# A change to a kernel

A Trainium2 kernel in Tile. Each change is traced through the code before it is run; then its result is given, and at the end why.

## The inputs

From the reference program:

~~~python
kernel_name = 'mk_gps_d2_gnn_r8_799b79'
~~~

The reference program's inputs, by name, type and shape:

~~~text
x: float32 [1250, 1024]
src: int32 [21250]
dst: int32 [21250]
L0_gnn_W: float32 [1024, 1024]
L0_gnn_b: float32 [1024]
L0_mix_Wq: float32 [1024, 1024]
L0_mix_bq: float32 [1024]
L0_mix_Wk: float32 [1024, 1024]
L0_mix_bk: float32 [1024]
L0_mix_Wv: float32 [1024, 1024]
L0_mix_bv: float32 [1024]
L0_mix_Wo: float32 [1024, 1024]
L0_mix_bo: float32 [1024]
L0_mix_projection: float32 [16, 256, 64]
L0_ffn_router_gate: float32 [1024, 8]
L0_ffn_gate_w: float32 [8, 1024, 512]
L0_ffn_up_w: float32 [8, 1024, 512]
L0_ffn_down_w: float32 [8, 512, 1024]
L1_gnn_W_self0: float32 [1024, 1024]
L1_gnn_W_neigh0: float32 [1024, 1024]
L1_gnn_b0: float32 [1024]
L1_gnn_W_self1: float32 [1024, 1024]
L1_gnn_W_neigh1: float32 [1024, 1024]
L1_gnn_b1: float32 [1024]
L1_mix_Wq: float32 [1024, 1024]
L1_mix_bq: float32 [1024]
L1_mix_Wk: float32 [1024, 1024]
L1_mix_bk: float32 [1024]
L1_mix_Wv: float32 [1024, 1024]
L1_mix_bv: float32 [1024]
L1_mix_Wo: float32 [1024, 1024]
L1_mix_bo: float32 [1024]
L1_mix_P: float32 [16, 64, 64]
L1_ffn_w12: float32 [8, 512, 1024]
L1_ffn_w3: float32 [8, 1024, 256]
L1_ffn_gate_w: float32 [8, 1024]
~~~

## The kernel

This version passes the check below. Parts that the changes do not touch are left out, as marked.

~~~python
from contextlib import ExitStack
from itertools import islice
from types import SimpleNamespace
import concourse.bass as bass
import concourse.tile as tile
from concourse import mybir
from concourse.masks import make_identity
from concourse._compat import with_exitstack
F32 = mybir.dt.float32
F32R = mybir.dt.float32r
F16 = mybir.dt.float16
BF16 = mybir.dt.bfloat16
I32 = mybir.dt.int32
U32 = mybir.dt.uint32
AF = mybir.ActivationFunctionType
OP = mybir.AluOpType
AX = mybir.AxisListType
PSUM = bass.MemoryType.PSUM
DRAM = bass.MemoryType.DRAM
P = 128
N = 1250
D = 1024
KB = D // P
T = 10
TS = [min(P, N - P * t) for t in range(T)]
TOK = [slice(P * t, P * t + TS[t]) for t in range(T)]
CHUNKS = [(0, 418), (418, 416), (834, 416)]
GROUPS = [(0, 4), (4, 8), (8, 10)]
NE = 21250
EC = NE // P
EB = 8
ADJ_D = P * 12210
HEADS = 16
F0 = 256
E = 8
I0 = 512
H1 = 256
CAP = 391
SLOTS = 392
WIDTHS = [248, 296, 344, SLOTS]
B = 32
NI = 13
NG = 4
ROWS = NI * B
WAVES = [(0, 4), (4, 8), (8, 10)]
BLOCKS = 10
UC = 4
NU = 12
COLS = NU * UC
WIDTHS1 = [128, 192, 256, 320, 384, 448, 512]
COUNTS = [P * (c + 1) for c in range(UC)]
LN_EPS = 1e-5
EXACT = 4096.0
@with_exitstack
def tile_gps(ctx: ExitStack, tc: tile.TileContext, a: dict, out: bass.AP):
    nc = tc.nc
    const = ctx.enter_context(tc.tile_pool(name="const", bufs=1))
    e = SimpleNamespace(
        wpool=ctx.enter_context(tc.tile_pool(name="weights", bufs=3)),
        small=ctx.enter_context(tc.tile_pool(name="small", bufs=3)),
        psum=ctx.enter_context(tc.tile_pool(name="psum", bufs=8, space=PSUM)))
    dram = ctx.enter_context(tc.tile_pool(name="dram", bufs=1, space=DRAM))
    ctx.enter_context(nc.allow_low_precision(reason="0/1 matrices are exact in bf16, edge counts in float32r"))
    e.ident = const.tile([P, P], F32, name="ident")
    make_identity(nc, e.ident)
    e.eps_t = const.tile([P, 1], F32, name="eps_t")
    nc.vector.memset(e.eps_t, LN_EPS)
    e.iota8 = const.tile([P, T, E], F32, name="iota8")
    nc.gpsimd.iota(e.iota8, pattern=[[0, T], [1, E]], base=0, channel_multiplier=0,
                   allow_small_or_imprecise_dtypes=True)
    e.ones_r = const.tile([P, P], F32R, name="ones_r")
    nc.vector.tensor_scalar(e.ones_r, e.ident, 0.0, 1.0, op0=OP.mult, op1=OP.add)
    e.ones = e.ones_r.bitcast(F32)
    e.dinv = const.tile([P, T], F32, name="dinv")
    e.minv = const.tile([P, T], F32, name="minv")
    e.many = const.tile([1, 1], I32, name="many")
    e.x1n_d = dram.tile([N + 1, D], F32, name="x1n_d")
    e.y_d = dram.tile([E * ROWS + 1, D], F32, name="y_d")
    e.slot_of = const.tile([P, T, 2], I32, name="slot_of")
    e.wts = const.tile([P, T, 2], F32, name="wts")
    e.adj_d = [dram.tile([ADJ_D, 1], F32, name=f"adj{i}_d") for i in range(2)]
    e.key_d = dram.tile([EC + 1, P], F32, name="key_d")
    e.x3n_d = dram.tile([N, D], F32, name="x3n_d")
    e.res_d = [dram.tile([N, D], F32, name=f"res{i}_d") for i in range(4)]
# ... lines 85 to 88 left out
def network(tc: tile.TileContext, a: dict, out: bass.AP, env: SimpleNamespace, exact: bool):
    nc = tc.nc
    wpool, small, psum = env.wpool, env.small, env.psum
    ident, eps_t, iota8 = env.ident, env.eps_t, env.iota8
    dinv, minv = env.dinv, env.minv
    x1n_d, adj_d, key_d = env.x1n_d, env.adj_d, env.key_d
    AGG = F32 if exact else F32R
    turn = [0]
    def evac(dst, src):
        turn[0] += 1
        if turn[0] % 2:
            nc.scalar.copy(dst, src)
        else:
            nc.vector.tensor_copy(dst, src)
    def bank(name):
        return psum.tile([P, 512], F32, name=name, tag="bank")
    def load_w(src, c0, name, rows=D, queue=None):
        w = wpool.tile([P, rows // P, 512], F32, name=name, tag="w")
        (queue or nc.sync).dma_start(w, src[:, c0:c0 + 512].rearrange("(k p) f -> p k f", p=P))
        return w
    def bcast(pool, src, c0, n, name, **kw):
        b = pool.tile([P, n], F32, name=name, **kw)
        nc.sync.dma_start(b, bass.AP(tensor=src.tensor, offset=src.offset + c0, ap=[[0, P], [1, n]]))
        return b
    def layernorm(dst, x, ts, last_on_act=False):
        st = small.tile([P, 2, 6], F32, name="st")
        for j in range(2):
            nc.vector.bn_stats(st[:ts, j, :], x[:, j * 512:(j + 1) * 512])
        mv = small.tile([P, 2], F32, name="mv")
        nc.vector.bn_aggr(mv[:ts], st[:ts].rearrange("p a b -> p (a b)"))
        sd = small.tile([P, 1], F32, name="sd")
        nc.scalar.activation(sd[:ts], mv[:ts, 1:2], AF.Sqrt, bias=eps_t[:ts])
        rs = small.tile([P, 1], F32, name="rs")
        nc.vector.reciprocal(rs[:ts], sd[:ts])
        if last_on_act:
            mm = small.tile([P, 1], F32, name="mm")
            nc.vector.tensor_scalar(mm[:ts], mv[:ts, 0:1], -1.0, None, op0=OP.mult)
            nc.scalar.activation(dst, x, AF.Identity, bias=mm[:ts])
            return nc.scalar.activation(dst, dst, AF.Copy, scale=rs[:ts])
        return nc.vector.tensor_scalar(dst, x, mv[:ts, 0:1], rs[:ts], op0=OP.subtract, op1=OP.mult)
    def transpose_rows(dst, src, t, nblk):
        ts = TS[t]
        for b0 in range(0, nblk, 4):
            pt = bank("pt")
            for b in range(4):
                nc.tensor.transpose(pt[:, b * P:b * P + ts], src[:, (b0 + b) * P:(b0 + b + 1) * P], ident[:ts, :ts])
            evac(dst[:, b0:b0 + 4, TOK[t]], pt.rearrange("p (b q) -> p b q", b=4)[:, :, :ts])
    def rows_of(xT, t, w, name, nk=KB, cols=512):
        pr = bank(name)
        for k in range(nk):
            nc.tensor.matmul(pr[:TS[t], :cols], xT[:, k, TOK[t]], w[:, k, :], start=(k == 0), stop=(k == nk - 1))
        return pr
    def parts_of(pool, shape, name):
        return [pool.tile(shape, AGG, name=name + half) for half in (("",) if exact else ("_hi", "_lo"))]
    def split(parts, src, scale=None):
        if scale is None:
            nc.scalar.copy(parts[0], src)
        else:
            nc.scalar.activation(parts[0], src, AF.Copy, scale=scale)
        if not exact:
            if scale is None:
                nc.vector.tensor_sub(parts[1], src, parts[0].bitcast(F32))
            else:
                nc.vector.scalar_tensor_tensor(parts[1], src, scale, parts[0].bitcast(F32), op0=OP.mult,
                                               op1=OP.subtract)
    def residual(pool, i, t, cols, bias):
        xr = pool.tile([P, 512], F32, name="xr", bufs=3)
        nc.sync.dma_start(xr[:TS[t]], (a["x"] if i is None else env.res_d[i])[TOK[t], cols])
        nc.gpsimd.tensor_add(xr[:TS[t]], xr[:TS[t]], bias[:TS[t]])
        return xr
    def by_width(n, widths, work):
        if len(widths) == 1:
            return work(widths[0])
        m = len(widths) // 2
        with tc.If(n <= widths[m - 1]) as cmp:
            by_width(n, widths[:m], work)
        with cmp.Else():
            by_width(n, widths[m:], work)
    s_x0 = ExitStack()
    xT = s_x0.enter_context(tc.tile_pool(name="x0T", bufs=1)).tile([P, KB, N], F32, name="x0T")
    w0 = load_w(a["L0_mix_Wk"], 0, "wk", queue=nc.scalar), load_w(a["L0_mix_Wv"], 0, "wv", queue=nc.scalar)
    def first_rows(lnp, t):
        ts = TS[t]
        xt = lnp.tile([P, D], F32, name="xt")
        nc.sync.dma_start(xt[:ts], a["x"][TOK[t], :])
        xn = lnp.tile([P, D], F32, name="xn")
        layernorm(xn[:ts], xt[:ts], ts)
        transpose_rows(xT, xn[:ts], t, KB)
    def edge_keys(edp, ew, enp):
        ezero = enp.tile([P, 407], F32, name="ezero")
# ... lines 179 to 183 left out
        for j, name in enumerate(("src", "dst")):
            ei = enp.tile([P, EC + 1], I32, name=name + "_i")
# ... lines 186 to 191 left out
            ef = enp.tile([P, EC + 1], F32, name=name + "_f")
            nc.vector.tensor_copy(ef, ei)
            ends.append(ef)
        key = edp.tile([P, EC + 1], F32, name="key")
        nc.vector.scalar_tensor_tensor(key, ends[0], float(N), ends[1], op0=OP.mult, op1=OP.add)
        for c0 in range(0, EC + 1, P):
# ... lines 198 to 200 left out
            kt = ew.tile([P, P], F32, name="keyT")
# ... lines 202 to 204 left out
    def edge_blocks(edp, ew, key):
        spare = edp.tile([P, 1], F32, name="spare")
        nc.gpsimd.iota(spare, pattern=[[0, 1]], base=N * N, channel_multiplier=1, allow_small_or_imprecise_dtypes=True)
        weight = edp.tile([P, P], F32, name="weight")
# ... lines 209 to 211 left out
        cnt = edp.tile([P, EC + 1], F32, name="cnt")
        dup = edp.tile([P, EC + 1], F32, name="dup")
        cell = edp.tile([P, EC + 1], I32, name="cell")
        for b0 in range(0, EC + 1, EB):
            n = min(EB, EC + 1 - b0)
            bs = slice(b0, b0 + n)
            row = ew.tile([P, EB, P], F32, name="keyrow")
            nc.sync.dma_start(row[:, :n, :].rearrange("p c q -> p (c q)"),
                              bass.AP(tensor=key_d.tensor, offset=key_d.offset + b0 * P, ap=[[0, P], [1, n * P]]))
            for c in range(n):
                e = b0 + c
                eq = ew.tile([P, P], BF16, name="eq")
# ... lines 224 to 226 left out
            off = ew.tile([P, EB], F32, name="off")[:, :n]
# ... lines 228 to 236 left out
    def normalized_heads(pool, w, b, dstT, before=lambda t: None):
        ready = None
        for t in range(T):
# ... lines 240 to 244 left out
            q = pool.tile([P, 512], F32, name="q")
            ready = q
            nc.vector.tensor_add(q[:ts], pr[:ts], b[:ts])
            sq = pool.tile([P, 512], F32, name="sq")
            nc.scalar.activation(sq[:ts], q[:ts], AF.Square)
            nr = small.tile([P, 8], F32, name="nr")
# ... lines 251 to 253 left out
            rn = small.tile([P, 8], F32, name="rn")
# ... lines 255 to 259 left out
    with tc.tile_pool(name="edges", bufs=1, side="right") as edp, \
            tc.tile_pool(name="mix0", bufs=1, side="right") as mp, \
            tc.tile_pool(name="mix0w", bufs=2, side="right") as mw:
        projT = mp.tile([P, HEADS // 2, F0], F32, name="projT")
        nc.scalar.dma_start(projT, a["L0_mix_projection"])
        kv = mp.tile([P, HEADS, 2, 65], F32, name="kv")
        with tc.tile_pool(name="mix0k", bufs=1, side="right") as kp, ExitStack() as s_edges:
            blocks = iter(())
            for half in range(2):
# ... lines 269 to 272 left out
                knT = kp.tile([P, 4, N], F32, name="knT")
                v = kp.tile([P, T, 8, 65], F32, name="v")
                nc.gpsimd.memset(v[:, :, :, 64:65], 1.0)
                if half == 0:
                    with tc.tile_pool(name="ln0", bufs=2) as lnp:
# ... lines 278 to 288 left out
                def key_features(pair, j):
# ... lines 290 to 296 left out
                    for hh in range(2):
                        kf = kfs[2 * pair + hh, j] = kp.tile([P, 2, F0], F32, name=f"kf{hh}", bufs=6 + 2 * hh)
# ... lines 299 to 320 left out
                if half == 0 and not exact:
                    ew = s_edges.enter_context(tc.tile_pool(name="edgew", bufs=2))
                    with tc.tile_pool(name="ends", bufs=1) as enp:
                        blocks = edge_blocks(edp, ew, edge_keys(edp, ew, enp))
        attnT = s_at0.enter_context(tc.tile_pool(name="attn0T", bufs=1)).tile([P, KB, N], F32, name="attn0T")
        with tc.tile_pool(name="mix0q", bufs=1, side="right") as qp:
            for half in range(2):
                wq = load_w(a["L0_mix_Wq"], half * 512, "wq")
                bq = bcast(mw, a["L0_mix_bq"], half * 512, 512, "bqk")
                qnT = qp.tile([P, 4, N], F32, name="qnT")
# ... lines 331 to 333 left out
                def features(u):
# ... lines 335 to 337 left out
                    qf = feats[u] = qp.tile([P, 2, 2, 512], F32, name="qf", bufs=2)
# ... lines 339 to 346 left out
                def attend(u):
# ... lines 348 to 351 left out
                    if g == 0:
                        ats[pair] = qp.tile([P, T, P], F32, name="at", bufs=2)
                    at = ats[pair]
                    for hh in range(2):
# ... lines 356 to 361 left out
                        for i0, i1 in ([(0, 4)] if n == 512 else [(0, 1), (1, 2)]):
                            ts = TS[t0 + i0]
                            den = small.tile([P, 4], F32, name="den")
# ... lines 365 to 368 left out
                def turned(pair):
                    at = ats.pop(pair)
                    for t0, t1 in GROUPS:
                        pt = bank("pat")
                        for i, t in enumerate(range(t0, t1)):
                            nc.tensor.transpose(pt[:, i * P:i * P + TS[t]], at[:TS[t], t, :], ident[:TS[t], :TS[t]])
                        n = sum(TS[t0:t1])
                        nc.scalar.copy(attnT[:, half * 4 + pair, t0 * P:t0 * P + n], pt[:, :n])
# ... lines 377 to 387 left out
    adj = s_adj.enter_context(tc.tile_pool(name="adj", bufs=1, side="right")).tile([P, T, N], AGG, name="adj")
    with tc.tile_pool(name="wo0", bufs=1) as bp:
        tables = [d[0:N * N, :].rearrange("(s d) o -> s (d o)", d=N) for d in adj_d]
        most = bp.tile([P, T], F32, name="most")
        nc.vector.memset(most, 0.0)
        for s in range(T):
            for c0 in (0, N // 2):
                cols = slice(c0, c0 + N // 2)
                two = []
                for i in range(2):
                    two.append(bp.tile([P, N // 2], F32, name=f"table{i}", bufs=2))
# ... lines 399 to 410 left out
        if not exact:
            most1 = bp.tile([P, 1], F32, name="most1")
# ... lines 413 to 418 left out
    if not exact:
        with tc.tile_pool(name="deg", bufs=1) as dp:
            degs = dp.tile([2, N], F32, name="degs")
# ... lines 422 to 439 left out
    def loops(op):
        for s in range(T):
            own = adj[:TS[s], s, TOK[s]]
            nc.gpsimd.tensor_tensor(own, own.bitcast(F32), ident[:TS[s], :TS[s]], op=op)
    def aggregate(pa, by_node, parts, to, t0=None):
        for s in range(T):
            for i, part in enumerate(parts):
                edges = adj[:TS[s], s, to]
                feats = part[:TS[s], s, :] if by_node else part[:TS[s], s, t0]
                nc.tensor.matmul(pa, edges if by_node else feats, feats if by_node else edges,
                                 start=(s == 0 and i == 0), stop=(s == T - 1 and i == len(parts) - 1))
    def top2(pool, vals, nt):
        mx = pool.tile([P, nt, E], F32, name="mx")
        ix = pool.tile([P, nt, E], U32, name="ix")
# ... lines 454 to 456 left out
        ixf = pool.tile([P, nt, 2], F32, name="ixf")
        nc.vector.tensor_copy(ixf, ix[:, :, 0:2])
        oh = pool.tile([P, 2, nt, E], F32, name="oh")
# ... lines 460 to 463 left out
    def weigh(pool, oh, w, nt, name):
        g = pool.tile([P, nt, E], F32, name=name)
        g2 = pool.tile([P, nt, E], F32, name=name + "2")
        nc.vector.tensor_mul(g, oh[:, 0], w[:, :, 0:1].to_broadcast([P, nt, E]))
        nc.vector.tensor_mul(g2, oh[:, 1], w[:, :, 1:2].to_broadcast([P, nt, E]))
        nc.vector.tensor_add(g, g, g2)
        return g
    loops(OP.add)
    s_gcn, s_route, s_table = ExitStack(), ExitStack(), ExitStack()
    gp = s_gcn.enter_context(tc.tile_pool(name="gcn", bufs=1, side="right"))
    gw = s_gcn.enter_context(tc.tile_pool(name="gcnw", bufs=2, side="right"))
    def gcn_features(half):
        w = load_w(a["L0_gnn_W"], half * 512, "wgcn")
        b = bcast(gp, a["L0_gnn_b"], half * 512, 512, "bgcn")
        hn = parts_of(gp, [P, T, 512], "hn")
        for t in range(T):
            pr = rows_of(xT, t, w, "ph")
            split([h[:TS[t], t, :] for h in hn], pr[:TS[t]], dinv[:TS[t], t:t + 1])
        return hn, b
    def gcn_rows(t, hn, b, x, spread=False):
        pg = bank("pg")
        aggregate(pg[:TS[t]], True, hn, TOK[t])
        r = gw.tile([P, 512], F32, name="rgcn")
        nc.vector.scalar_tensor_tensor(r[:TS[t]], pg[:TS[t]], dinv[:TS[t], t:t + 1], b[:TS[t]],
                                       op0=OP.mult, op1=OP.add)
        if spread:
            nc.scalar.activation(r[:TS[t]], r[:TS[t]], AF.Relu)
            nc.gpsimd.tensor_add(x, r[:TS[t]], x)
        else:
            nc.vector.scalar_tensor_tensor(x, r[:TS[t]], 0.0, x, op0=OP.max, op1=OP.add)
    hn, b = gcn_features(0)
    for t in range(T):
        xr = gw.tile([P, 512], F32, name="xrg", bufs=3)
# ... lines 497 to 501 left out
    rp = s_route.enter_context(tc.tile_pool(name="route0", bufs=1))
    idx = rp.tile([P, E * NG], I32, name="idx")
    idx_q = rp.tile([P, 4, E * NG], I32, name="idx_q")
    taken = rp.tile([1, E], I32, name="taken")
    with tc.tile_pool(name="route0a", bufs=1) as ra, tc.tile_pool(name="route0w", bufs=2) as rw:
        zero = ra.tile([P, KB], F32, name="zero")
# ... lines 508 to 510 left out
        token = ra.tile([P, T, 2], F32, name="token")
        nc.gpsimd.iota(token, pattern=[[P, T], [0, 2]], base=1, channel_multiplier=1,
                       allow_small_or_imprecise_dtypes=True)
        slots = ra.tile([P, P], F32, name="slots")
        nc.gpsimd.iota(slots, pattern=[[1, P]], base=0, channel_multiplier=0, allow_small_or_imprecise_dtypes=True)
        quarter = ra.tile([P, 1], F32, name="quarter")
        for j in range(4):
            nc.vector.memset(quarter[j * B:(j + 1) * B], float(j))
        before = ra.tile([P, P], BF16, name="before")
# ... lines 520 to 522 left out
        rg = ra.tile([P, KB, E], F32, name="rg")
        nc.sync.dma_start(rg, a["L0_ffn_router_gate"].rearrange("(k p) e -> p k e", p=P))
        lg = ra.tile([P, T, E], F32, name="lg")
        nc.vector.memset(lg, 0.0)
        wts = env.wts
        expert = ra.tile([P, T, 2], F32, name="expert")
        g2 = ra.tile([P, T, 40], F32, name="g2")
        nc.vector.memset(g2, 0.0)
        oh2 = ra.tile([P, 2, T, 40], F32, name="oh2")
        nc.vector.memset(oh2, 0.0)
        gT = ra.tile([40, N], F32R, name="gT")
        ohT = ra.tile([40, 2, N], F32R, name="ohT")
        count = ra.tile([P, T, 2, 6], F32, name="count")
        nc.vector.memset(count, 0.0)
        counted = {}
        power = ra.tile([P, 1], F32, name="power")
        def normalise(t, xt):
            ts = TS[t]
            xn = rw.tile([P, D], F32, name="xn1")
            layernorm(xn[:ts], xt[:ts], ts, last_on_act=t < T - 1)
            if t == T - 1:
                tc.keep_in_program_order(nc.scalar.activation(power, eps_t, AF.Exp))
            nc.sync.dma_start(x1n_d[TOK[t], :], xn[:ts])
            return xn
        def logits(t, xn):
            ts = TS[t]
            xnt = rw.tile([P, KB, P], F32, name="xnt")
            for b0 in (0, 4):
                pt = bank("pt1")
                for b in range(4):
                    nc.tensor.transpose(pt[:, b * P:b * P + ts], xn[:ts, (b0 + b) * P:(b0 + b + 1) * P],
                                        ident[:ts, :ts])
                nc.scalar.copy(xnt[:, b0:b0 + 4, :ts], pt.rearrange("p (b q) -> p b q", b=4)[:, :, :ts])
            pl = bank("plg")
            for k in range(KB):
                nc.tensor.matmul(pl[:ts, :E], xnt[:, k, :ts], rg[:, k, :], start=(k == 0), stop=(k == KB - 1))
            nc.scalar.copy(lg[:ts, t, :], pl[:ts, :E])
        def choose(t0, t1):
            nt, tt = t1 - t0, slice(t0, t1)
            l = lg[:, tt, :]
            m = rw.tile([P, nt], F32, name="m")
# ... lines 564 to 571 left out
            den = rw.tile([P, nt], F32, name="dentop")
# ... lines 573 to 577 left out
            gr = rw.tile([P, nt, E], F32R, name="gr")
# ... lines 579 to 584 left out
        def turn_over(t0, t1):
            n = sum(TS[t0:t1])
            for src, dst in ((g2, gT), (oh2[:, 0], ohT[:, 0]), (oh2[:, 1], ohT[:, 1])):
                pt = bank("ptg")
                for i, t in enumerate(range(t0, t1)):
                    nc.tensor.transpose(pt[:40, i * P:i * P + TS[t]], src[:TS[t], t, :], ident[:TS[t], :TS[t]])
                nc.scalar.copy(dst[:, t0 * P:t0 * P + n], pt[:40, :n])
        def add_count(t, k, row, mask=None, op=None):
            n = row.shape[1]
            c = counted[t, k] = counted.get((t, k), -1) + 1
            junk = rw.tile([P, 512], BF16, name="junk")
            if mask is None:
                nc.vector.tensor_scalar(junk[:TS[t], :n], row, wts[:TS[t], t, k:k + 1], None, op0=op, op1=OP.add,
                                        accum_out=count[:TS[t], t, k, c:c + 1])
            else:
                nc.vector.scalar_tensor_tensor(junk[:TS[t], :n], row, wts[:TS[t], t, k:k + 1], mask, op0=OP.is_equal,
                                               op1=OP.mult, accum_out=count[:TS[t], t, k, c:c + 1])
# ... lines 602 to 615 left out
        def rank(wave):
            t0, t1 = WAVES[wave]
            for k in range(2):
                for t in range(t0):
                    compare(t, k, t0, t1)
                for t in range(t0, t1):
                    for w0, w1 in WAVES[:wave + 1]:
                        compare(t, k, w0, w1)
        ready, chosen = [], []
        for t in range(T + 2):
            if t < T:
                xt = rw.tile([P, D], F32, name="xt1", bufs=3)
# ... lines 628 to 643 left out
        tb = s_table.enter_context(tc.tile_pool(name="table", bufs=1, side="right"))
        spread = tb.tile([P, 4, P], F32, name="spread")
        nc.gpsimd.iota(spread.rearrange("p i (j r) -> p i j r", r=B), pattern=[[-B, 4], [0, 4], [-1, B]], base=0,
                       channel_multiplier=1, allow_small_or_imprecise_dtypes=True)
        above = ra.tile([P, T, 2], F32, name="above")
        nc.vector.tensor_reduce(above, count, AX.X, OP.add)
        keep = ra.tile([P, T, 2], F32, name="keep")
        nc.vector.tensor_scalar(keep, above, CAP - 0.5, None, op0=OP.is_gt)
        grp = ra.tile([P, T, 2], F32, name="grp")
# ... lines 653 to 655 left out
        place = ra.tile([P, T, 2], F32, name="place")
# ... lines 657 to 659 left out
        hit = tb.tile([P, T, 2, E * NG], F32, name="hit")
        nc.vector.tensor_tensor(hit, slots[:, :E * NG].unsqueeze(1).unsqueeze(1).to_broadcast([P, T, 2, E * NG]),
                                grp.unsqueeze(3).to_broadcast([P, T, 2, E * NG]), op=OP.is_equal)
        what = tb.tile([P, T, 2, E * NG], F32R, name="what")
        nc.vector.tensor_mul(what, hit, token.unsqueeze(3).to_broadcast([P, T, 2, E * NG]))
        at = tb.tile([P, T, 2, P], F32R, name="at_slot")
# ... lines 666 to 673 left out
        spread_r = tb.tile([P, 4, P], F32R, name="spread_r")
        nc.vector.tensor_scalar(spread_r, spread, 0.0, None, op0=OP.is_equal)
        row = ra.tile([P, E * NG], F32R, name="row")
        lone = ra.tile([P, E * NG], F32, name="lone")
# ... lines 678 to 680 left out
        full = ra.tile([P, E * NG], F32R, name="full")
# ... lines 682 to 684 left out
        took = ra.tile([1, E], F32, name="took")
# ... lines 686 to 690 left out
        four = ra.tile([P, 4, E * NG], F32, name="four")
# ... lines 692 to 694 left out
        nc.vector.scalar_tensor_tensor(above, expert, float(ROWS), above, op0=OP.mult, op1=OP.add)
# ... lines 696 to 701 left out
    rows1 = s_rows.enter_context(tc.tile_pool(name="rows1", bufs=3, side="right"))
    loops(OP.subtract)
    with s_route:
        quarters = x1n_d.rearrange("n (j f) -> (n j) f", j=4)
        with tc.tile_pool(name="moe0", bufs=1) as mp:
            def first_columns():
                xeT = mp.tile([P, KB, ROWS], F32, name="xeT", bufs=2)
                room = [mp.tile([P, NI, B, KB], F32, name=n).rearrange("p i c b -> p (i c b)") for n in ("xq", "ye")]
                for g in range(NG):
                    n = min(P, SLOTS - g * P)
                    xe = room[g // 3][:, g % 3 * D:(g % 3 + 1) * D]
                    nc.gpsimd.indirect_dma_start(
                        out=xe, out_offset=None, in_=x1n_d,
                        in_offset=bass.IndirectOffsetOnAxis(ap=idx[:, g:g + 1], axis=0))
                    for b0 in (0, 4):
                        pt = bank("pte")
                        for b in range(4):
                            nc.tensor.transpose(pt[:, b * P:b * P + n], xe[:n, b0 + b::KB], ident[:n, :n])
                        evac(xeT[:, b0:b0 + 4, g * P:g * P + n], pt.rearrange("p (b q) -> p b q", b=4)[:, :, :n])
                return xeT
            def rows_for(e):
                xq = mp.tile([P, NI, B, KB], F32, name="xq")
                for i in range(NI):
                    g = e * NG + i // 4
                    nc.gpsimd.indirect_dma_start(
                        out=xq[:, i].rearrange("p c b -> p (c b)"), out_offset=None, in_=quarters,
                        in_offset=bass.IndirectOffsetOnAxis(ap=idx_q[:, i % 4, g:g + 1], axis=0))
                return xq
            def columns(xq):
                xeT = mp.tile([P, KB, ROWS], F32, name="xeT", bufs=2)
                for i0 in range(0, NI, 4):
                    i1 = min(i0 + 4, NI)
                    nc.vector.transpose(xeT.rearrange("p b (i r) -> p i b r", r=B)[:, i0:i1],
                                        xq[:, i0:i1].rearrange("p i c b -> p i b c"))
                return xeT
            def weights(e):
                wg, wu = (wpool.tile([P, KB, I0], F32, name=n, tag="w") for n in ("wg", "wu"))
                for w, name in ((wg, "gate"), (wu, "up")):
                    nc.sync.dma_start(w, a[f"L0_ffn_{name}_w"][e].rearrange("(p k) f -> p k f", k=KB))
                wd = mp.tile([P, I0 // P, D], F32, name="wd")
                load = (nc.sync if e else nc.scalar).dma_start(wd, a["L0_ffn_down_w"][e].rearrange("(k p) f -> p k f", p=P))
                if e == 0:
                    tc.keep_in_program_order(load)
                return wg, wu, wd
            xeT = first_columns()
            ws = weights(0)
            number = [nc.values_load(taken[0:1, e:e + 1], min_val=0, max_val=CAP) for e in range(E)]
            for e in range(E):
                wg, wu, wd = ws
                hT = mp.tile([P, I0 // P, SLOTS], F32, name="hT")
                if e + 1 < E:
                    xq = rows_for(e + 1)
                for i in range(I0 // P):
                    ic = slice(i * P, (i + 1) * P)
                    pg, pu = bank("pgate"), bank("pup")
                    sg = mp.tile([P, SLOTS], F32, name="sg", bufs=2)
                    def gate_up(n):
                        for pw, w in ((pg, wg), (pu, wu)):
                            for k in range(KB):
                                nc.tensor.matmul(pw[:, :n], w[:, k, ic], xeT[:, k, :n],
                                                 start=(k == 0), stop=(k == KB - 1))
                        nc.scalar.activation(sg[:, :n], pg[:, :n], AF.Silu)
                        nc.vector.tensor_mul(hT[:, i, :n], sg[:, :n], pu[:, :n])
                    by_width(number[e], WIDTHS, gate_up)
                    if i == 1:
                        wdb = mp.tile([P, I0 // P, KB, P], F32, name="wdb")
# ... lines 768 to 771 left out
                ye = mp.tile([P, NI, B, KB], F32, name="ye")
                for b0 in range(0, KB, 4):
                    pys = [bank("py") for _ in range(4)]
                    def down(n):
                        for b, py in enumerate(pys, b0):
                            for i in range(I0 // P):
                                nc.tensor.matmul(py[:, :n], wdb[:, i, b, :], hT[:, i, :n],
                                                 start=(i == 0), stop=(i == I0 // P - 1))
                            nc.vector.memset(py[:, n:ROWS], 0.0)
                            nc.vector.transpose(ye[:, :, :, b], py[:, :ROWS].rearrange("p (i r) -> p i r", r=B))
                    by_width(number[e], WIDTHS, down)
                for j in range(4):
                    (nc.sync if e == E - 1 and j % 2 else nc.scalar).dma_start(
                        env.y_d[e * ROWS:(e + 1) * ROWS, j * KB * B:(j + 1) * KB * B].rearrange("(i r) f -> r i f", r=B),
                        ye[j * B:(j + 1) * B].rearrange("p i c b -> p i (c b)"))
                if e + 1 < E:
                    ws = weights(e + 1)
    root = small.tile([P, 1], F32, name="root")
    tc.keep_in_program_order(nc.scalar.activation(root, eps_t, AF.Sqrt))
    s_moe = ExitStack()
    mp1 = s_moe.enter_context(tc.tile_pool(name="route1", bufs=1))
    gw = mp1.tile([P, KB, E], F32, name="gw")
    nc.sync.dma_start(gw, a["L1_ffn_gate_w"].rearrange("(k p) e -> p k e", p=P))
    sc = mp1.tile([P, T, E], F32, name="sc")
    nc.vector.memset(sc, 0.0)
    s_pick = ExitStack()
    pk = s_pick.enter_context(tc.tile_pool(name="pick1", bufs=1))
    oh = pk.tile([P, 2, T, E], F32, name="oh1")
    wts = pk.tile([P, 2, T], F32, name="wts1")
    both = pk.tile([P, T, E], BF16, name="both")
    so_far = pk.tile([P, T, E], BF16, name="so_far")
    nc.vector.memset(so_far[:, 0, :], 0.0)
    s_x1 = ExitStack()
    xT = s_x1.enter_context(tc.tile_pool(name="x1T", bufs=1)).tile([P, KB, N], F32, name="x1T")
    with tc.tile_pool(name="mix1", bufs=1) as mp:
        projT = mp.tile([P, KB, P], F32, name="proj1")
# ... lines 808 to 810 left out
        kv = mp.tile([P, KB, P], F32, name="kv1")
        nc.vector.memset(kv, 0.0)
        bqT = mp.tile([P, KB], F32, name="bqT")
        nc.sync.dma_start(bqT, a["L1_mix_bq"])
        bkT = mp.tile([P, KB], F32, name="bkT")
        nc.sync.dma_start(bkT, a["L1_mix_bk"])
        def heads_T(pool, w, b, half, pair):
            qT = pool.tile([P, N], F32, name="qT")
            for c0, n in CHUNKS:
                pq = bank("pqT")
                for k in range(KB):
                    nc.tensor.matmul(pq[:, :n], w[:, k, pair * P:(pair + 1) * P], xT[:, k, c0:c0 + n],
                                     start=(k == 0), stop=(k == KB - 1))
                nc.scalar.activation(qT[:, c0:c0 + n], pq[:, :n], AF.Identity,
                                     bias=b[:, half * 4 + pair:half * 4 + pair + 1])
            return qT
        with tc.tile_pool(name="mix1k", bufs=1) as kp:
            for half in range(2):
# ... lines 829 to 834 left out
                v = kp.tile([P, T, 512], F32, name="v1")
                s_ln = ExitStack()
                if half == 0:
                    lnp = s_ln.enter_context(tc.tile_pool(name="ln1", bufs=2))
                for t in range(T):
                    if half == 0:
                        ts = TS[t]
                        xt = rows1.tile([P, D], F32, name="xt2")
# ... lines 843 to 846 left out
                        for k in range(2):
                            yt = lnp.tile([P, D], F32, name=f"yt{k}")
# ... lines 849 to 862 left out
                kq = s_k.enter_context(tc.tile_pool(name="mix1h", bufs=2))
                for pair in range(4):
                    hp = half * 4 + pair
                    kT = heads_T(kq, wk, bkT, half, pair)
                    kf = kq.tile([P, T, P], F32, name="kf1")
# ... lines 868 to 885 left out
        with tc.tile_pool(name="attn1T", bufs=1) as ap_:
            attnT = ap_.tile([P, KB, N], F32, name="attn1T")
            with tc.tile_pool(name="mix1q", bufs=2) as qp:
                for half in range(2):
                    wq = load_w(a["L1_mix_Wq"], half * 512, "wq1")
                    for pair in range(4):
                        hp = half * 4 + pair
                        qT = heads_T(qp, wq, bqT, half, pair)
                        qfs = [qp.tile([P, 418], F32, name="qf1", bufs=4) for _ in CHUNKS]
# ... lines 895 to 902 left out
            with tc.tile_pool(name="wo1", bufs=1) as bp:
# ... lines 904 to 913 left out
    h1T = s_sage.enter_context(tc.tile_pool(name="h1T", bufs=1, side="right")).tile([P, KB, N], F32, name="h1T")
    with tc.tile_pool(name="sage0", bufs=1) as sp, tc.tile_pool(name="sage0w", bufs=2) as sw:
        b0T = sp.tile([P, KB], F32, name="b0T")
        nc.sync.dma_start(b0T, a["L1_gnn_b0"])
        mrow = sp.tile([P, N], F32, name="mrow")
        for t0, t1 in GROUPS:
            n = sum(TS[t0:t1])
            pm = bank("pmrow")
            for i, t in enumerate(range(t0, t1)):
                diag = sw.tile([P, P], F32, name="diag")
# ... lines 924 to 928 left out
        for half in range(2):
            wn = load_w(a["L1_gnn_W_neigh0"], half * 512, "wn")
            w = load_w(a["L1_gnn_W_self0"], half * 512, "ws")
            for quarter in range(2):
# ... lines 933 to 937 left out
                for f in range(2):
                    fb = half * 4 + quarter * 2 + f
                    for c0, n in CHUNKS:
# ... lines 941 to 945 left out
                        sm = sw.tile([P, 418], F32, name="sm", bufs=1)
# ... lines 947 to 950 left out
    def logits1(t, xn):
        ts = TS[t]
        xnt = pw.tile([P, KB, P], F32, name="xnt1", bufs=1)
        for b0 in (0, 4):
            pt = bank("pt3")
            for b in range(4):
                nc.tensor.transpose(pt[:, b * P:b * P + ts], xn[:ts, (b0 + b) * P:(b0 + b + 1) * P], ident[:ts, :ts])
            evac(xnt[:, b0:b0 + 4, :ts], pt.rearrange("p (b q) -> p b q", b=4)[:, :, :ts])
        pl = bank("psc")
        for k in range(KB):
            nc.tensor.matmul(pl[:ts, :E], xnt[:, k, :ts], gw[:, k, :], start=(k == 0), stop=(k == KB - 1))
        nc.vector.tensor_copy(sc[:ts, t, :], pl[:ts, :E])
    def choose1(t0, t1):
# ... lines 964 to 966 left out
        pr2 = pw.tile([P, nt, 2], F32, name="pr2")
        nc.vector.tensor_sub(pr2, mx[:, :, 0:2], mx[:, :, 0:1].to_broadcast([P, nt, 2]))
        nc.scalar.activation(pr2, pr2, AF.Exp)
        den = pw.tile([P, nt], F32, name="den1")
# ... lines 971 to 976 left out
    with tc.tile_pool(name="sage1", bufs=1) as sp, tc.tile_pool(name="pick1w", bufs=2) as pw:
        for half in range(2):
# ... lines 979 to 986 left out
            if half:
                rows = wpool.tile([P, 4, D], F32, name="rows", tag="w")
# ... lines 989 to 1016 left out
    mp2 = s_moe.enter_context(tc.tile_pool(name="units1", bufs=1, side="right"))
    idx = mp2.tile([P, UC], I32, name="idx1")
    idx_q = mp2.tile([P, UC, COLS], I32, name="idx_q1")
    idx_s = mp2.tile([P, COLS], I32, name="idx_s1")
    gate = mp2.tile([P, COLS], F32, name="gate1")
    unit_e = mp2.tile([1, NU], I32, name="unit_e")
    taken = mp2.tile([1, NU], I32, name="taken1")
    with tc.tile_pool(name="cells", bufs=1) as cp:
        order = cp.tile([P, P], BF16, name="order")
# ... lines 1026 to 1028 left out
        ones_b = cp.tile([P, P], BF16, name="ones_b")
        nc.vector.memset(ones_b, 1.0)
        token1 = cp.tile([P, T], F32, name="token_1")
        nc.gpsimd.iota(token1, pattern=[[P, T]], base=1, channel_multiplier=1, allow_small_or_imprecise_dtypes=True)
        count = cp.tile([P, P], F32, name="count1")
        nc.gpsimd.iota(count, pattern=[[1, P]], base=0, channel_multiplier=0, allow_small_or_imprecise_dtypes=True)
        spread = cp.tile([P, 4, P], F32, name="spread1")
        nc.gpsimd.iota(spread.rearrange("p i (j r) -> p i j r", r=B), pattern=[[-B, 4], [0, 4], [-1, B]], base=0,
                       channel_multiplier=1, allow_small_or_imprecise_dtypes=True)
        spread_r = cp.tile([P, 4, P], F32R, name="spread1_r")
        nc.vector.tensor_scalar(spread_r, spread, 0.0, None, op0=OP.is_equal)
        quarter = cp.tile([P, 1], F32, name="quarter1")
        for j in range(4):
            nc.vector.memset(quarter[j * B:(j + 1) * B], float(j))
        steps = cp.tile([P, BLOCKS], F32, name="steps")
        nc.vector.tensor_scalar(steps, count[:, :BLOCKS], float(P), 0.5, op0=OP.mult, op1=OP.add)
        full = cp.tile([P, BLOCKS - 1], F32, name="full1")
        nc.vector.tensor_scalar(full, count[:, :BLOCKS - 1], float(P), P - 0.5, op0=OP.mult, op1=OP.add)
        run = [cp.tile([P, 16], F32, name=f"run{i}") for i in range(2)]
# ... lines 1048 to 1058 left out
        ahead = cp.tile([P, T, E], F32, name="ahead")
# ... lines 1060 to 1062 left out
        pick = cp.tile([P, 2, T, E], F32, name="pick")
        nc.vector.tensor_mul(pick, oh, ahead.unsqueeze(1).to_broadcast([P, 2, T, E]))
        rank = cp.tile([P, 2, T], F32, name="rank")
        nc.vector.tensor_reduce(rank, pick, AX.X, OP.add)
        over = cp.tile([P, 2, T, BLOCKS - 1], F32, name="over")
        nc.vector.tensor_tensor(over, rank.unsqueeze(3).to_broadcast([P, 2, T, BLOCKS - 1]),
                                full.unsqueeze(1).unsqueeze(1).to_broadcast([P, 2, T, BLOCKS - 1]), op=OP.is_gt)
        block = cp.tile([P, 2, T], F32, name="block")
        nc.vector.tensor_reduce(block, over, AX.X, OP.add)
        pos = cp.tile([P, 2, T], F32, name="pos")
        nc.vector.scalar_tensor_tensor(pos, block, -float(P), rank, op0=OP.mult, op1=OP.add)
        blocks = cp.tile([P, E, BLOCKS], F32, name="blocks")
        nc.vector.tensor_tensor(blocks, pN[:, :E].unsqueeze(2).to_broadcast([P, E, BLOCKS]),
                                steps.unsqueeze(1).to_broadcast([P, E, BLOCKS]), op=OP.is_gt)
        nb = cp.tile([P, E], F32, name="nb")
        nc.vector.tensor_reduce(nb, blocks, AX.X, OP.add)
        more = cp.tile([P, E], F32, name="more")
# ... lines 1080 to 1085 left out
        of_unit = cp.tile([1, NU, E], F32, name="of_unit")
        nc.vector.tensor_tensor(of_unit, count[0:1, :NU].unsqueeze(2).to_broadcast([1, NU, E]),
                                run[1][0:1, 8:16].unsqueeze(1).to_broadcast([1, NU, E]), op=OP.is_ge)
        its = cp.tile([1, NU], F32, name="its")
        nc.vector.tensor_reduce(its, of_unit, AX.X, OP.add)
        nc.vector.tensor_scalar(unit_e, its, E - 1.0, None, op0=OP.min)
        per = cp.tile([P, 2, E], F32, name="per")
        each = cp.tile([P, E], F32, name="each")
# ... lines 1094 to 1097 left out
        mine = cp.tile([P, 2, 2, T], F32, name="mine")
        pick2 = cp.tile([P, 2, 2 * T, E], F32, name="pick2")
# ... lines 1100 to 1103 left out
        nth = cp.tile([P, 2, T], F32, name="nth")
        nc.vector.tensor_tensor(nth, rank, room, op=OP.is_ge)
        third = cp.tile([P, 2, T], F32, name="third")
# ... lines 1107 to 1112 left out
        w_hi = cp.tile([P, 2, T], F32R, name="w_hi")
        nc.vector.tensor_copy(w_hi, wts)
        w_lo = cp.tile([P, 2, T], F32, name="w_lo")
        nc.vector.tensor_sub(w_lo, wts, w_hi.bitcast(F32))
        at = cp.tile([P, 2, T, P], F32R, name="at_pos")
        hit = cp.tile([P, 2, T, COLS], F32, name="hit_cell")
        what = cp.tile([P, 2, T, 3, COLS], F32R, name="what1")
# ... lines 1120 to 1135 left out
        row = cp.tile([P, COLS], F32R, name="row1")
        nc.vector.tensor_scalar(row, pt[:, :COLS], -1.0, 0.0, op0=OP.add, op1=OP.max)
        nc.vector.tensor_copy(idx, row[:, :UC].bitcast(F32))
        used = cp.tile([P, COLS], F32R, name="used")
# ... lines 1140 to 1142 left out
        took = cp.tile([1, NU], F32, name="took1")
# ... lines 1144 to 1148 left out
        four = cp.tile([P, UC, COLS], F32, name="four1")
# ... lines 1150 to 1152 left out
        none = cp.tile([P, COLS], F32, name="none")
# ... lines 1154 to 1160 left out
    with tc.tile_pool(name="moe1", bufs=2) as ep:
        SP, ACT = mybir.EngineType.SP, mybir.EngineType.Activation
        def load_unit(w, which, queue):
            queue.dma_start(w[0], a["L1_ffn_w12"][bass.ds(which, 1)].rearrange("e (p k) f -> p (e k) f", k=KB))
            queue.dma_start(w[1], a["L1_ffn_w3"][bass.ds(which, 1)].rearrange("e (k p) f -> p (e k) f", p=P))
        def places():
            return (wpool.tile([P, KB, 2 * H1], F32, name="w12", tag="w"),
                    ep.tile([P, H1 // P, D], F32, name="w3", bufs=3))
        def expert_of(u, engine):
            return nc.values_load(unit_e[0:1, u:u + 1], engines=(engine,), min_val=0, max_val=E - 1)
        ws = places()
        load_unit(ws, expert_of(0, SP), nc.sync)
        xe = ep.tile([P, UC, D], F32, name="xe1", bufs=1)
        for c in range(UC):
            nc.gpsimd.indirect_dma_start(
                out=xe[:, c], out_offset=None, in_=env.x3n_d,
                in_offset=bass.IndirectOffsetOnAxis(ap=idx[:, c:c + 1], axis=0))
        number = [nc.values_load(taken[0:1, u:u + 1], min_val=0, max_val=UC * P) for u in range(NU)]
        queues = [(nc.sync, SP) if u > 2 else (nc.scalar, ACT) for u in range(NU)]
        which = [None] + [expert_of(u, queues[u][1]) for u in range(1, NU)]
        def when(u, work):
            if u < 5:
                return work()
            with tc.If(number[u] >= 1):
                work()
        xeT = ep.tile([P, KB, UC * P], F32, name="xeT1")
        def turn_first(n):
            for c in range(n // P):
                for b0 in (0, 4):
                    pt = bank("pte1")
                    for b in range(4):
                        nc.tensor.transpose(pt[:, b * P:(b + 1) * P], xe[:, c, b0 + b::KB], ident)
                    evac(xeT[:, b0:b0 + 4, c * P:(c + 1) * P], pt.rearrange("p (b q) -> p b q", b=4))
        def fetch(u):
            xq = ep.tile([P, UC * 4, B, KB], F32, name="xq1")
            def work(n):
                for i in range(n // B):
                    nc.gpsimd.indirect_dma_start(
                        out=xq[:, i].rearrange("p c b -> p (c b)"), out_offset=None, in_=quarters3,
                        in_offset=bass.IndirectOffsetOnAxis(
                            ap=idx_q[:, i % 4, u * UC + i // 4:u * UC + i // 4 + 1], axis=0))
            when(u, lambda: by_width(number[u], COUNTS, work))
            return xq
        by_width(number[0], COUNTS, turn_first)
        coming = [fetch(1)]
        for u in range(NU):
            later = u + 1 < NU
            if u + 2 < NU:
                coming.append(fetch(u + 2))
            if later:
                xq = coming.pop(0)
                xeT2 = ep.tile([P, KB, UC * P], F32, name="xeT1")
                ws2 = places()
            w12, w3 = ws
            hT = ep.tile([P, H1 // P, UC * P], F32, name="h3T")
            def turn(n):
                for c in range(n // P):
                    i0, i1 = 4 * c, 4 * c + 4
                    nc.vector.transpose(xeT2.rearrange("p b (i r) -> p i b r", r=B)[:, i0:i1],
                                        xq[:, i0:i1].rearrange("p i c b -> p i b c"))
            def unit():
                if later:
                    when(u + 1, lambda: load_unit(ws2, which[u + 1], queues[u + 1][0]))
                for i in range(H1 // P):
                    def gate_up(n):
                        m = -(-n // P) * P
                        p1, p2 = bank("p1"), bank("p2")
                        for pw_, off in ((p1, 0), (p2, H1)):
                            for k in range(KB):
                                nc.tensor.matmul(pw_[:, :n], w12[:, k, off + i * P:off + (i + 1) * P], xeT[:, k, :n],
                                                 start=(k == 0), stop=(k == KB - 1))
                        sg = ep.tile([P, UC * P], F32, name="sg1")
                        nc.scalar.activation(sg[:, :n], p1[:, :n], AF.Silu)
                        nc.vector.tensor_mul(hT[:, i, :n], sg[:, :n], p2[:, :n])
                        if n < m:
                            nc.vector.memset(hT[:, i, n:m], 0.0)
                    by_width(number[u], WIDTHS1, gate_up)
                if later:
                    when(u + 1, lambda: by_width(number[u + 1], COUNTS, turn))
                def down(n):
                    sent = []
                    for c in range(n // P):
                        ye = ep.tile([P, D], F32, name="ye1", bufs=6)
                        own = gate[:, u * UC + c:u * UC + c + 1]
                        for half in range(2):
                            py = bank("py1")
                            for i in range(H1 // P):
                                nc.tensor.matmul(py, hT[:, i, c * P:(c + 1) * P], w3[:, i, half * 512:(half + 1) * 512],
                                                 start=(i == 0), stop=(i == H1 // P - 1))
                            if half:
                                nc.scalar.activation(ye[:, 512:], py, AF.Copy, scale=own)
                            else:
                                nc.vector.tensor_scalar(ye[:, :512], py, own, None, op0=OP.mult)
                        add = nc.gpsimd.indirect_dma_start(
                            out=out, out_offset=bass.IndirectOffsetOnAxis(
                                ap=idx_s[:, u * UC + c:u * UC + c + 1], axis=0),
                            in_=ye, in_offset=None, bounds_check=N - 1, oob_is_err=False, compute_op=OP.add)
                        for other in sent:
                            tc.declare_no_dep(add.ins, other.ins, reason="no token is twice at an expert")
                        sent.append(add)
                by_width(number[u], COUNTS, down)
            when(u, unit)
            if later:
                xeT, ws = xeT2, ws2
    s_moe.close()
def _columns(v):
    return v.reshape(KB, P).T
def _pairs(w):
    h, f, d = w.shape
    return w.reshape(h // 2, 2, f, d).transpose(1, 3, 0, 2).reshape(2 * d, h // 2, f)
_LAYOUT = {
# ... lines 1272 to 1284 left out
def kernel(**inputs):
# ... lines 1286 to 1292 left out
    for name, v in inputs.items():
# ... lines 1294 to 1296 left out
        args[name] = nc.dram_tensor(f"in_{name}_dram", v.shape, _mybir.dt.from_np(v.dtype), kind="ExternalInput").ap()
    out = nc.dram_tensor("out_0_dram", (N, D), _mybir.dt.float32, kind="ExternalOutput").ap()
# ... lines 1299 to 1303 left out
~~~

## The check

Each version is built for the chip and then run in the instruction-level simulator with its race detector on. The run must end, and the outputs must be finite and agree with the reference within bounds. A version can fail by a data race, a semaphore race, a deadlock, NaN or inf, wrong values, a read of memory that it has not written, or a refusal by the build. The simulator fills memory that was never written with NaN and refuses most reads of bytes that still belong to an earlier tile. Tile gives a tile its slot at its first write; tiles of one tag take their slots in the order in which the code first writes them, while other ready work may be reordered; a deadlock over slots is found when the kernel is built.

## Change 1, to the kernel above

~~~diff
--- before.py
+++ after.py
@@ -47,7 +47,6 @@
 UC = 4
 NU = 12
 COLS = NU * UC
-WIDTHS1 = [128, 192, 256, 320, 384, 448, 512]
 COUNTS = [P * (c + 1) for c in range(UC)]
 LN_EPS = 1e-5
 EXACT = 4096.0
@@ -1161,8 +1160,9 @@
     with tc.tile_pool(name="moe1", bufs=2) as ep:
         SP, ACT = mybir.EngineType.SP, mybir.EngineType.Activation
         def load_unit(w, which, queue):
-            queue.dma_start(w[0], a["L1_ffn_w12"][bass.ds(which, 1)].rearrange("e (p k) f -> p (e k) f", k=KB))
-            queue.dma_start(w[1], a["L1_ffn_w3"][bass.ds(which, 1)].rearrange("e (k p) f -> p (e k) f", p=P))
+            for part, name, order in ((w[0], "w12", "e (p k) f -> p (e k) f"), (w[1], "w3", "e (k p) f -> p (e k) f")):
+                tc.keep_in_program_order(queue.dma_start(
+                    part, a["L1_ffn_" + name][bass.ds(which, 1)].rearrange(order, p=P)))
         def places():
             return (wpool.tile([P, KB, 2 * H1], F32, name="w12", tag="w"),
                     ep.tile([P, H1 // P, D], F32, name="w3", bufs=3))
@@ -1172,9 +1172,9 @@
         load_unit(ws, expert_of(0, SP), nc.sync)
         xe = ep.tile([P, UC, D], F32, name="xe1", bufs=1)
         for c in range(UC):
-            nc.gpsimd.indirect_dma_start(
+            tc.keep_in_program_order(nc.gpsimd.indirect_dma_start(
                 out=xe[:, c], out_offset=None, in_=env.x3n_d,
-                in_offset=bass.IndirectOffsetOnAxis(ap=idx[:, c:c + 1], axis=0))
+                in_offset=bass.IndirectOffsetOnAxis(ap=idx[:, c:c + 1], axis=0)))
         number = [nc.values_load(taken[0:1, u:u + 1], min_val=0, max_val=UC * P) for u in range(NU)]
         queues = [(nc.sync, SP) if u > 2 else (nc.scalar, ACT) for u in range(NU)]
         which = [None] + [expert_of(u, queues[u][1]) for u in range(1, NU)]
@@ -1202,8 +1202,7 @@
             when(u, lambda: by_width(number[u], COUNTS, work))
             return xq
         by_width(number[0], COUNTS, turn_first)
-        coming = [fetch(1)]
-        for u in range(NU):
+        def units_from(u, xeT, ws, coming):
             later = u + 1 < NU
             if u + 2 < NU:
                 coming.append(fetch(u + 2))
@@ -1223,7 +1222,6 @@
                     when(u + 1, lambda: load_unit(ws2, which[u + 1], queues[u + 1][0]))
                 for i in range(H1 // P):
                     def gate_up(n):
-                        m = -(-n // P) * P
                         p1, p2 = bank("p1"), bank("p2")
                         for pw_, off in ((p1, 0), (p2, H1)):
                             for k in range(KB):
@@ -1232,9 +1230,7 @@
                         sg = ep.tile([P, UC * P], F32, name="sg1")
                         nc.scalar.activation(sg[:, :n], p1[:, :n], AF.Silu)
                         nc.vector.tensor_mul(hT[:, i, :n], sg[:, :n], p2[:, :n])
-                        if n < m:
-                            nc.vector.memset(hT[:, i, n:m], 0.0)
-                    by_width(number[u], WIDTHS1, gate_up)
+                    by_width(number[u], COUNTS, gate_up)
                 if later:
                     when(u + 1, lambda: by_width(number[u + 1], COUNTS, turn))
                 def down(n):
@@ -1259,9 +1255,12 @@
                             tc.declare_no_dep(add.ins, other.ins, reason="no token is twice at an expert")
                         sent.append(add)
                 by_width(number[u], COUNTS, down)
+                if later and u == NU - 2:
+                    units_from(u + 1, xeT2, ws2, coming)
             when(u, unit)
-            if later:
-                xeT, ws = xeT2, ws2
+            if later and not (u == NU - 2):
+                units_from(u + 1, xeT2, ws2, coming)
+        units_from(0, xeT, ws, [fetch(1)])
     s_moe.close()
 def _columns(v):
     return v.reshape(KB, P).T
~~~

### Trace

1. The diff, hunk by hunk.
 - The constant `WIDTHS1` goes.
 - `load_unit` becomes a loop over `w[0]` ("w12", tag `w`, 3 bufs) and `w[1]` (`w3`, 3 bufs). `p=P` is given where `k=KB` was given for w12, and each DMA is wrapped in `tc.keep_in_program_order`.
 - The four gathers into `xe[:, c]` get the same wrapper.
 - `for u in range(NU)` becomes `units_from(u, xeT, ws, coming)`.
 - `gate_up` loses `m` and its memset of `hT[:, i, n:m]`, and runs over `COUNTS` in place of `WIDTHS1`.
 - Unit 11 is emitted inside the body of unit 10; the others follow `when(u, unit)`.
 - No new buffer, bank tag or hand-written semaphore appears.

2. `WIDTHS1`. Is a use left? The only printed use is `by_width(number[u], WIDTHS1, gate_up)`, which is replaced. The omitted stretches in this area come before the "moe1" pool, and nothing printed there needs a width list.

3. `load_unit` shapes. For w12, one expert is [1, 1024, 512], since D = 1024 and 2*H1 = 512. In "e (p k) f -> p (e k) f" with p = 128, k = 1024/128 = 8 = KB, so row p*8+k lands at partition p, block k, exactly as before. The destination is [128, 8, 512]. For w3, [1, 256, 1024] under "e (k p) f -> p (e k) f" gives k = 2, and the tile is `[P, H1 // P, D]` = [128, 2, 1024]. The names concatenate to "L1_ffn_w12" and "L1_ffn_w3", the old keys. The pairing of x rows also holds: `xe[:, c, b0 + b::KB]` takes feature p*8+b to partition p, matching w12.

4. Ordering wrapper on the loads. Could a kept order block a slot? Tag `w` has 3 slots. At u = 0, unit 0 holds one and unit 1's load takes a second; at u = 5, unit 5 and unit 6 hold two; at u = 10, unit 10 and unit 11. Unit u-1's tile has its last reads in `gate_up` of u-1, earlier in the code. `w3` has 3 slots and its last read is in `down` of u-1, also earlier. A release needed by a kept DMA therefore depends only on earlier instructions, and program order itself cannot close a cycle there. The wrapper already surrounds a DMA (`tc.keep_in_program_order(load)`) and activations; the wrapper only fixes order, and no line shows a reordering that the body needs.

5. Ordering wrapper on the `xe` gathers. They read `idx`, written by `nc.vector.tensor_copy(idx, row[:, :UC].bitcast(F32))` earlier, and `env.x3n_d`. `xe` has `bufs=1` and a single tile, first written here. All producers precede it in code. No slot wait points forward.

6. `gate_up` over `COUNTS`. Does it read columns of `xeT` nobody wrote? For unit 0, `by_width(number[0], COUNTS, turn_first)` fills columns 0..n-1 with n from [128, 256, 384, 512]. For a later unit, `by_width(number[u + 1], COUNTS, turn)` writes blocks 4c..4c+3 for c < n/128, again n columns. `gate_up` uses the same register and the same list. With 130 tokens: n = 256 in the turn, 256 in `gate_up`. With 0 tokens for u < 5: 128 in each. With 512: 512, and `p1[:, :512]` is 2 KiB, one bank, the limit the Trainium skill's PSUM page gives for a matmul output.

7. The removed memset. Who now writes the tail of `hT` read by `down`? Formerly with 130 tokens n was 192, m was 256, and columns 192..255 were zeroed. Now `tensor_mul(hT[:, i, :n], ...)` writes all 256 columns for i = 0 and 1, and `down` reads c = 0, 1, that is columns 0..255. The tail is covered.

8. Do the tail values matter? Columns 192..255 now hold the result for gathered filler rows instead of zeros. Columns 130..191 held such results already. `idx` is `max(pt - 1, 0)`, a valid row, and the fetch brings all n/32 blocks, so the data are finite. Filler rows' scatter is controlled by `idx_s`, with `bounds_check=N - 1, oob_is_err=False`; the lines that fill `idx_s` and `gate` are partly left out. The old path, however, also gave `down` columns 130..191 with nonzero values, so whatever protects those is per cell and covers the rest.

9. The recursion, by hand. First call: u = 0, `coming` = [fetch(1)]. Append fetch(2); pop the fetch for 1; allocate `xeT2` and `ws2`; emit `unit`; then call u = 1 with these. At u = 1, fetch(3) is appended and the fetch for 2 popped. At u = 9, fetch(11) is appended and the one for 10 popped. At u = 10, 12 < 12 is false, and the fetch for 11 is popped. At u = 11, `later` is false: nothing is popped, and `turn`, which names `xeT2`, is defined but not called. Emission order up to unit 10 equals the old loop's. Each closure has its own `u`, and the lambdas run at once.

10. Unit 11 inside `If(number[10] >= 1)`. Could it be skipped although it has tokens? Its load and turn were already inside unit 10's `unit`, under `when(u, unit)`, followed by `when(u + 1, ...)`. So a nonempty unit 11 with an empty unit 10 would already have read an unloaded `w12`. The counts are also against it: units are assigned by cumulative bounds (`of_unit` compares the unit number with `run[1][0:1, 8:16]`), so filled units form a prefix, as far as the printed lines show. Unit 11 is still emitted exactly once, as the outer call is barred by `not (u == NU - 2)`.

11. Slots and depth inside that block. `h3T` has 2: units 10 and 11. `xeT1` has 2: units 10 and 11, the latter already written. `sg1` has 2 and `ye1` has 6, with releases by earlier readers. Nesting: unit 10, unit 11, then two `by_width` levels, four in all; before, `gate_up` had one `when` plus three levels for seven widths, also four.

12. The accumulating scatters. The Trainium skill's DMA page warns that an accumulate beside another access of the same bytes loses writes. `declare_no_dep` is confined to `sent`, local to one `down(n)`; adds of unit 10 and unit 11 keep the tracked dependency on `out`. Nesting removes no wait between them.

13. Forecast. The riskiest new access is the read of `hT` by `down` without the zero fill, closed by `by_width(number[u], COUNTS, gate_up)` using the same list and register as `down`. Next is the nested last unit, closed by the earlier placement of its load and turn in the same block. The remaining doubt is how the builder takes kept order inside conditionals. The version is expected to pass.

Verdict before the run: it passes the check (chance of passing: 87 in 100).

### Result

The version passed the check.

## Why change 1 passed

A near version deadlocked:

~~~text
DeadlockException: Deadlock detected!
Tile xq1_19537 (needed by I-19538, BassTileConditionalBlock from kernel.py::1184) is waiting for a slot of tag 'xq1' (without tag= or offset=, a tile's tag is its name) of pool 'moe1' (bufs=2); all of that tag's slots are held by xq1_18650, xq1_19093.
If the tiles on a line above must be live at the same time, raise bufs= for their tag or give some of them another tag.
  line 1296, in kernel: with _tile.TileContext(nc) as tc:
~~~

From that version to this one:

~~~diff
--- before.py
+++ after.py
@@ -541,5 +541,5 @@
             layernorm(xn[:ts], xt[:ts], ts, last_on_act=t < T - 1)
             if t == T - 1:
-                (nc.scalar.activation(power, eps_t, AF.Exp))
+                tc.keep_in_program_order(nc.scalar.activation(power, eps_t, AF.Exp))
             nc.sync.dma_start(x1n_d[TOK[t], :], xn[:ts])
             return xn
@@ -741,5 +741,5 @@
                 load = (nc.sync if e else nc.scalar).dma_start(wd, a["L0_ffn_down_w"][e].rearrange("(k p) f -> p k f", p=P))
                 if e == 0:
-                    (load)
+                    tc.keep_in_program_order(load)
                 return wg, wu, wd
             xeT = first_columns()
@@ -787,5 +787,5 @@
                     ws = weights(e + 1)
     root = small.tile([P, 1], F32, name="root")
-    (nc.scalar.activation(root, eps_t, AF.Sqrt))
+    tc.keep_in_program_order(nc.scalar.activation(root, eps_t, AF.Sqrt))
     s_moe = ExitStack()
     mp1 = s_moe.enter_context(tc.tile_pool(name="route1", bufs=1))
@@ -1162,5 +1162,5 @@
         def load_unit(w, which, queue):
             for part, name, order in ((w[0], "w12", "e (p k) f -> p (e k) f"), (w[1], "w3", "e (k p) f -> p (e k) f")):
-                (queue.dma_start(
+                tc.keep_in_program_order(queue.dma_start(
                     part, a["L1_ffn_" + name][bass.ds(which, 1)].rearrange(order, p=P)))
         def places():
@@ -1173,5 +1173,5 @@
         xe = ep.tile([P, UC, D], F32, name="xe1", bufs=1)
         for c in range(UC):
-            (nc.gpsimd.indirect_dma_start(
+            tc.keep_in_program_order(nc.gpsimd.indirect_dma_start(
                 out=xe[:, c], out_offset=None, in_=env.x3n_d,
                 in_offset=bass.IndirectOffsetOnAxis(ap=idx[:, c:c + 1], axis=0)))
@@ -1256,7 +1256,9 @@
                         sent.append(add)
                 by_width(number[u], COUNTS, down)
-                if later:
+                if later and u == NU - 2:
                     units_from(u + 1, xeT2, ws2, coming)
             when(u, unit)
+            if later and not (u == NU - 2):
+                units_from(u + 1, xeT2, ws2, coming)
         units_from(0, xeT, ws, [fetch(1)])
     s_moe.close()
~~~

The tightest place is tag `xq1` of pool "moe1", `bufs=2`, once unit code sits inside another unit's conditional. The rule comes from the message and from how conditionals are scheduled: an `If` body is one discrete unit, so a tile first written before the block and read inside it gives back its slot only after the block.

In the near version `if later: units_from(u + 1, xeT2, ws2, coming)` nests every unit. From u = 5 `when` opens a real `If`. Tiles for units 6 and 7 are then already fetched outside, the one for 6 is read by `turn` inside, and `units_from(6)` asks for unit 8's tile in the same block. That agrees with "all of that tag's slots are held by xq1_18650, xq1_19093"; which units the ids stand for is likely, not printed.

Here only `u == NU - 2`, which is 10, nests. In unit 11, `if u + 2 < NU` is 13 < 12, and `later` is false: no fetch, no `xeT1`, no weights are asked for inside. Its `h3T` can take unit 9's slot, free once the earlier block ended. The other differing lines, the `keep_in_program_order` wrappers, are not tested alone: not run.

On a chip. No chip run of this version is shown, and a pass in the simulator leaves that open.

The trace in hindsight. Steps 9 and 11 together carry the result: step 9 has "12 < 12 is false" at unit 10, so nothing is fetched after unit 11's tile, and step 11 covers the `h3T`, `sg1` and `ye1` slots asked for inside the nest. Step 11 leaves `xq1` out of its list and does not state that a tile first written outside a conditional and read inside it keeps its slot until the block ends, so the tightest spot was closed without being named; step 13 ranks the `hT` tail first instead. The pass settles, for the simulator, the doubt about kept order inside conditionals and the filler columns. Steps 8 and 10 lean on left-out lines for `idx_q`, `idx_s`, `gate` and the prefix of filled units.

To carry over. When a loop body is moved inside a conditional of the previous trip, list for each tag the tiles first written outside that block and read in it or after it, and check for each tag with such tiles that what the block allocates fits in the slots left over.
